# A change to a kernel

A Trainium2 kernel in raw Bass. Each change is traced through the code before it is run; then its result is given, and at the end why.

## The inputs

From the reference program:

~~~python
kernel_name = 'mk_perceiver_d1_seqx_r4_199f71'
~~~

The reference program's inputs, by name, type and shape:

~~~text
x: float32 [32, 64, 512]
ctx_2048: float32 [32, 256, 512]
mask_BxS2_bk0: bool [32, 256]
L0_attn_wq_a_w: float32 [384, 512]
L0_attn_wq_a_b: float32 [384]
L0_attn_q_norm_w: float32 [384]
L0_attn_wq_b_w: float32 [3072, 384]
L0_attn_wq_b_b: float32 [3072]
L0_attn_wkv_a_w: float32 [192, 512]
L0_attn_wkv_a_b: float32 [192]
L0_attn_kv_norm_w: float32 [128]
L0_attn_wkv_b_w: float32 [4096, 128]
L0_attn_wo_w: float32 [512, 2048]
L0_attn_wo_b: float32 [512]
L0_ffn_gate_w: float32 [512, 8]
L0_ffn_up_w: float32 [512, 2048]
L0_ffn_down_w: float32 [2048, 512]
L0_ffn_expert_weight: float32 [512, 512]
L0_ffn_ln_gamma: float32 [512]
L0_ffn_ln_beta: float32 [512]
~~~

## The kernel

This version passes the check below. Parts that the changes do not touch are left out, as marked.

~~~python
from contextlib import ExitStack
import concourse.bass as bass
from concourse import mybir
F32 = mybir.dt.float32
F32R = mybir.dt.float32r
BF16 = mybir.dt.bfloat16
U8 = mybir.dt.uint8
U16 = mybir.dt.uint16
ALU = mybir.AluOpType
ACT = mybir.ActivationFunctionType
AX_X = mybir.AxisListType.X
P = 128
BATCH, SEQ, HID, CTX = 32, 64, 512, 256
TOK = BATCH * SEQ
PAIRS = TOK // P
KH = HID // P
HEADS, QLR, KVLR, NOPE, ROPE, VD = 16, 384, 128, 128, 64, 128
KQ = QLR // P
QKD = NOPE + ROPE
ZW = QLR + KVLR + ROPE
# ... lines 21 to 30 left out
def bcast_rows(ap, rows=P):
    return ap.rearrange("(a d) -> a d", a=1).broadcast_to([rows, ap.shape[0]])
# ... lines 33 to 38 left out
def room(shape, dt=F32):
    n = BYTES[dt]
    for d in shape[1:]:
        n *= d
    return -(-n // 32) * 32
class Area:
    def __init__(self, nc, stage, at, end):
        self.nc, self.stage, self.at, self.end = nc, stage, at, end
    def __call__(self, name, shape, dt=F32):
        t = self.nc.alloc_sbuf_tensor_at(self.stage + "_" + name, shape, dt, offset=self.at)
        self.at += room(shape, dt)
        assert self.at <= self.end, (name, self.at, self.end)
        return t
    def pair(self, name, shape):
        return self(name + "_hi", shape, F32R), self(name + "_lo", shape, F32R)
WQ_COLS = HEADS * QKD
RAW_A, RAW_B = 2 * HEADS * P + KQ * WQ_COLS + 6 * HID, 10 * HID
OVER_X = 10
class Memory:
    def __init__(self, nc):
        def at(name, shape, offset, dt=F32):
            return nc.alloc_sbuf_tensor_at("m_" + name, shape, dt, offset=offset)
        low = -(-nc.sbuf_base // 64) * 64
        base, top = low + 7168, 229344
        self.low = Area(nc, "m", low, base)
        end = top - 2176
        kept = Area(nc, "m", end, top)
        self.vec_rows, self.vec_cols = kept("vec_rows", [VECTORS + HP, P]), kept("vec_cols", [P, VECTORS])
        self.ident = kept("ident", [P, P])
        self.causal = kept("causal", [P, SEQ])
        self.q_bias, self.rope_bias = kept("q_bias", [P, HEADS]), kept("rope_bias", [P, HP])
        self.neg_half, self.eps = kept("neg_half", [P, 4]), kept("eps", [P, 4])
        tile = room([P, HID])
        half = room([P, HEADS * P])
        wq, wvo = room([P, KQ, WQ_COLS]), room([P, HEADS, HID])
        self.raw = at("raw", [P, RAW_A + RAW_B], base)
        self.keys_raw = self.raw[:, 0:HEADS * P].rearrange("p (h c) -> p h c", h=HEADS)
        self.values_raw = self.raw[:, HEADS * P:2 * HEADS * P].rearrange("p (h c) -> p h c", h=HEADS)
        self.wq_raw = self.raw[:, 2 * HEADS * P:2 * HEADS * P + KQ * WQ_COLS].rearrange("p (k n) -> p k n", k=KQ)
        self.out_raw = self.raw[:, 2 * HEADS * P + KQ * WQ_COLS:].rearrange("p (h n) -> p h n", h=HEADS)
        unit = [P, HEADS // 4 * 2 * P]
        self.sc, self.pT_hi = at("sc", unit, base), at("pT_hi", unit, base, F32R)
        self.pT_lo = at("pT_lo", unit, base + room(unit), F32R)
        self.oT_hi = at("oT_hi", [P, HEADS // 4, 4 * P], base + 2 * room(unit), F32R)
        self.wq_lo = at("wq_lo", [P, KQ, WQ_COLS], base + 2 * half, F32R)
        self.wvo_lo = at("wvo_lo", [P, HEADS, HID], base + 2 * half + wq, F32R)
        tail = base + 2 * half + wq + wvo
        self.x_tiles = tail - OVER_X * tile
        ctx = tail + (PAIRS - OVER_X) * tile
        self.loads = Area(nc, "m", tail, ctx)
        self.contexts = Area(nc, "x", ctx, ctx + 8 * KH * tile)
        self.rest = Area(nc, "x", ctx + 8 * KH * tile, end)
        self.wq_hi = at("wq_hi", [P, KQ, WQ_COLS], ctx, F32R)
        self.wvo_hi = at("wvo_hi", [P, HEADS, HID], ctx + wq, F32R)
        a = ctx + wq + wvo
        self.after = (a, end)
        def over(name, shape, offset, dt=F32):
            return nc.alloc_sbuf_tensor_at("f_" + name, shape, dt, offset=offset)
        def weight(name, shape, hi, lo):
            return (over(name + "_hi", shape, hi, F32R), over(name + "_raw", shape, lo), over(name + "_lo", shape, lo, F32R))
        self.up = weight("up", [P, KH, INTER], ctx, base + 2 * half)
        self.down = weight("down", [P, KI, HID], ctx + wq, base + 2 * half + wq)
        up = room([P, KH, INTER])
        quad, part, z_in = 4 * tile, KH // 2 * room([P, 4 * P]), room([P, 4, ZW + ROPE])
        self.x2 = [over("x2_0", [P, 4, HID], tail), over("x2_1", [P, 4, HID], a)]
        self.xn = over("xn", [P, HID], tail + z_in)
        ex = room([P, KH, NEXP + HID])
        ex_at = a + quad
        self.ex = weight("ex", [P, KH, NEXP + HID], ex_at, ex_at + ex)
        self.h = over("h", [P, 2, 512], low)
        start, slots = ex_at + 2 * ex, 6 * tile
        self.hT = ([over(f"hT_hi{n}", [P, 4 * P], start + n * tile, F32R) for n in range(6)],
                   [over(f"hT_lo{n}", [P, 4 * P], base + n * tile, F32R) for n in range(6)])
        self.y = [over("y0", [P, HID], tail + quad), over("y1", [P, HID], base + slots),
                  over("y2", [P, HID], low + 2 * tile), over("y3", [P, HID], base + slots + tile)]
        self.gamma = over("gamma", [P, HID], start + slots)
        self.beta = over("beta", [P, HID], start + slots + tile)
        xnT_hi = over("xnT_hi", [P, KH, 4 * P], start + slots + 2 * tile, F32R)
        assert start + slots + 2 * tile + quad <= end
        at_lo = base + 2 * half + up
        xnT_lo = over("xnT_lo", [P, 2, (ctx + up - at_lo) // 4], at_lo, F32R)
        self.xnT = (xnT_hi, xnT_lo[:, :, 0:part // 4].rearrange("p a (k n) -> p a k n", k=KH // 2))
        free = Area(nc, "f", low + 3 * tile, base)
        self.stats, self.mv = ([free(f"{name}{n}", [P, 4, width]) for n in range(2)] for name, width in (("stats", 6), ("mv", 2)))
        self.ve, self.rstd = ([free(f"{name}{n}", [P, 4]) for n in range(2)] for name in ("ve", "rstd"))
        self.top, self.scale = free("top", [P, 4, 8]), free("scale", [P, 4])
class Banks:
    def __init__(self, nc, ctx):
        (self.turn0, self.free, self.score, self.prob, self.turn1, self.read, self.z0, self.z1) = (
            ctx.enter_context(nc.psum_tensor("b_" + n, [P, 512], F32))
            for n in "turn0 free score prob turn1 read z0 z1".split())
        self.ring = [self.turn0, self.free, self.score, self.prob]
def stage_x(nc, ctx, A, scratch, mem, banks, w):
    sb, pair = mem.rest, mem.rest.pair
    x_all = nc.alloc_sbuf_tensor_at("x_x_all", [P, PAIRS, HID], F32, offset=mem.x_tiles)
    RING = 4
# ... lines 135 to 138 left out
    w_raw = nc.alloc_sbuf_tensor_at("x_w_raw", [P, KH, ZW], F32, offset=sb.at)
# ... lines 140 to 156 left out
    stats = [sb("stats0", [P, 6]), sb("stats1", [P, 6])]
# ... lines 158 to 170 left out
    s = {n: ctx.enter_context(nc.semaphore("x_" + n)) for n in (
# ... lines 172 to 174 left out
        "stats0 var0 eps0 rstd0 shift0 norm0 turned0 xT0 stats1 var1 eps1 rstd1 shift1 norm1 turned1 xT1_hi xT1_lo "
        "scored maxed exped inverted validated p_turned pT "
        "read x1_done z_made z_biased squared q_var q_rstd q_scaled z_parts z_kv z_rope").split()}
# ... lines 178 to 183 left out
    ZH = ZW // 2
    def has(p):
        return 0 <= p < PAIRS
    def slots(slot):
# ... lines 188 to 194 left out
    def sync(sp):
# ... lines 196 to 255 left out
        slots(slot)
        return dict(store_z=store_z, store_x1=store_x1)
    def gpsimd(pool):
# ... lines 259 to 264 left out
        g.affine_select(out=ident[:], in_=ident[:], compare_op=ALU.not_equal, fill=1.0, base=0,
# ... lines 266 to 305 left out
        slots(slot)
        return dict(latent_rstd=latent_rstd, rstd_of=rstd_of, rotate=rotate)
    def scalar(act):
        a = nc.scalar
        flat = "p k n -> p (k n)"
        def norm(k, p, dst, src):
            act.wait_ge(s[f"shift{k}"], p + 1)
            act.wait_ge(s[f"turned{k}"], p)
            a.activation(dst[:], src, ACT.Identity, scale=rstd[k][:], bias=shift[k][:]).then_inc(s[f"norm{k}"], 1)
        def turned0(p):
            act.wait_ge(s["turned0"], p + 1)
            act.wait_ge(s["scored"], p)
            a.copy(xnT0[:].rearrange(flat), b_turn0[:]).then_inc(s["xT0"], 1)
        def turned1_hi(p, par):
# ... lines 320 to 322 left out
            a.copy(xnT1[par][0][:].rearrange(flat), b_turn1[:]).then_inc(s["xT1_hi"], 1)
# ... lines 324 to 328 left out
        def turned_probs(p):
            act.wait_ge(s["p_turned"], p + 1)
            act.wait_ge(s["read"], p)
            a.copy(pT[:].rearrange(flat), b_prob[:, 0:CTX]).then_inc(s["pT"], 1)
# ... lines 333 to 338 left out
        def scale_q(p, par):
            act.wait_ge(s["q_rstd"], p + 1)
            act.wait_ge(s[f"z_stored{par}"], 8 * (p - par))
            a.activation(zbuf[:, par, 0:QLR], zb[:, par, 0:QLR], ACT.Copy, scale=q_rstd[:, 0:1]).then_inc(s["q_scaled"], 1)
# ... lines 343 to 362 left out
        slots(slot)
        return dict(turned_probs=turned_probs, turned1_hi=turned1_hi, squares=squares, scale_q=scale_q,
                    norm1=lambda p: norm(1, p, xn1, x_all[:, p]))
    def vector(dve):
# ... lines 367 to 369 left out
        def split(lo, src, hi, done):
            v.tensor_tensor(lo, src, hi.bitcast(F32), ALU.subtract).then_inc(done, 1)
        def var(k, p, src):
            n = count(dve, held, p + 1)
            v.bn_stats(stats[k][:], src).then_inc(s[f"stats{k}"], 1)
            dve.wait_ge(s["x_loaded0"], 16)
            dve.wait_ge(s[f"shift{k}"], p)
            dve.wait_ge(s[f"stats{k}"], n)
            v.bn_aggr(mean_var[k][:], stats[k][:]).then_inc(s[f"var{k}"], 1)
# ... lines 379 to 386 left out
        def latent_var(p):
            dve.wait_ge(s["q_rstd"], p)
            dve.wait_ge(s["squared"], 2 * (p + 1))
            for n, width in enumerate((QLR, KVLR)):
                v.tensor_scalar(q_var[:, n:n + 1], ssq[:, n:n + 1], 1.0 / width, 1e-6, ALU.mult, ALU.add).then_inc(s["q_var"], 1)
# ... lines 392 to 396 left out
        def turned1_lo(p, par):
# ... lines 398 to 400 left out
            split(xnT1[par][1][:].rearrange(flat), b_turn1[:], xnT1[par][0][:].rearrange(flat), s["xT1_lo"])
# ... lines 402 to 419 left out
        def bias(p, par):
            for n in range(2):
# ... lines 422 to 427 left out
                cols = slice(ZH * n, ZH * n + ZH)
                v.tensor_tensor(zb[:, par, cols], b_z[n][:, 0:ZH], qkv_b[:, cols], ALU.add).then_inc(s["z_biased"], 1)
        def slot(p, par):
# ... lines 431 to 446 left out
            if p == 2:
                dve.wait_ge(s["w_hi"], 1)
                split(w_lo[:].rearrange(flat), w_raw[:].rearrange(flat), w_hi[:].rearrange(flat), s["w_lo"])
# ... lines 450 to 453 left out
        slots(slot)
        return dict(turned1_lo=turned1_lo, latent_var=latent_var, residual=residual,
                    latent_kv=latent_kv, bias=bias)
    def tensor(pe):
# ... lines 458 to 470 left out
        def project(p, par):
# ... lines 472 to 475 left out
            for n in range(2):
                pe.wait_ge(s["z_biased"], 2 * p)
                cols = slice(ZH * n, ZH * n + ZH)
                for k in range(KH):
                    mm = mm3(nc, b_z[n][:, 0:ZH], (xnT1_hi[:, k], xnT1_lo[:, k]), (w_hi[:, k, cols], w_lo[:, k, cols]),
                             k == 0, k == KH - 1)
                mm.then_inc(s["z_made"], 1)
        def score(p):
# ... lines 484 to 490 left out
            for k in range(KH):
                if p == 0 and k % 2 == 0:
                    pe.wait_ge(s[f"ctxT_first{k // 2}"], 16)
                for b in range(2):
                    rows = slice(SEQ * b, SEQ * b + SEQ)
                    mm = t.matmul(b_score[rows, 0:CTX], xnT0[:, k, rows], ctxT[:, p % RING, k, CTX * b:CTX * b + CTX],
                                  start=False, stop=k == KH - 1)
            mm.then_inc(s["scored"], 1)
        def read(p):
# ... lines 500 to 503 left out
            for c in range(chunks):
                for b in range(2):
                    rows = slice(SEQ * b, SEQ * b + SEQ)
                    mm = t.matmul(b_read[rows], pT[:, c, rows], ctx_in[:, p % RING, chunks * b + c],
                                  start=c == 0, stop=c == chunks - 1)
            mm.then_inc(s["read"], 1)
# ... lines 510 to 528 left out
        slots(slot)
        return dict(read=read, project=project, turn1=turn1)
# ... lines 531 to 538 left out
def stage_m(nc, ctx, A, scratch, mem, banks, w, x):
    NP_COLS = HEADS * NOPE
    T4 = 4
    TT = T4 * P
    GROUPS = PAIRS // T4
    HU = 4
    UNITS = HEADS // HU
    PE_COLS = HU * ROPE
    TILES = (2, 3, 0, 1)
    def sem_set(names):
        return {n: ctx.enter_context(nc.semaphore("m_" + n)) for n in names.split()}
    wq_hi, wq_lo, wvo_hi, wvo_lo = mem.wq_hi, mem.wq_lo, mem.wvo_hi, mem.wvo_lo
    q_bias, rope_bias, ident, causal = mem.q_bias, mem.rope_bias, mem.ident, mem.causal
    load, low, sb = mem.loads, mem.low, Area(nc, "m", *mem.after)
    z_in = load("z_in", [P, T4, ZW + ROPE])
    wo_b = load("wo_b", [P, HID])
    by_sin, swapped = low("by_sin", [P, TT]), low("swapped", [P, TT])
    cos, sin = low("cos", [P, SEQ]), low("sin", [P, SEQ])
    HB = T4 * HU
    mx, es, rs = low("mx", [P, HB]), low("es", [P, HB]), low("rs", [P, HB])
    x1 = sb("x1", [P, T4, HID])
    oT_lo = sb("oT_lo", [P, HU, TT], F32R)
    kv_hi, kv_lo = sb.pair("kv", [P, T4, KVLR])
    keys_all = sb("keys", [P, 2, T4, 2, SEQ])
# ... lines 563 to 565 left out
    sc, pT_hi, pT_lo, oT_hi = mem.sc, mem.pT_hi, mem.pT_lo, mem.oT_hi
    HALF = HB * SEQ // 2
    z_t = scratch["z"].rearrange("(g j p) d -> g p j d", j=T4, p=P)
    z_loaded = ctx.enter_context(nc.semaphore("m_z_loaded"))
    def load_z(sp, g):
        sp.dma_start(z_in[:, :, 0:ZW], z_t[g]).then_inc(z_loaded, 16)
        sp.dma_start(z_in[:, :, ZW:ZW + ROPE], z_t[g][:, :, QLR + KVLR:ZW]).then_inc(z_loaded, 16)
    b_q, b_s, b_w, b_r = ([banks.z0, banks.z1], [banks.turn0, banks.free], [banks.score, banks.prob], [banks.turn1, banks.read])
    b_o = [b_q, b_r]
# ... lines 575 to 581 stand in the diff
    def slots(eng, slot):
        for n in range(UNITS):
            slot(0, n, n)
        with eng.Fori(1, GROUPS - 1) as g:
            for n in range(UNITS):
                slot(g, n, g * UNITS + n)
        for n in range(UNITS - 1):
            slot(GROUPS - 1, n, UNITS * (GROUPS - 1) + n)
    def runs(g, n, lag=0):
        if not isinstance(g, int):
            return True
        u = UNITS * g + n - lag
        return 0 <= u < UNITS * GROUPS
    def has_next(g):
        return not isinstance(g, int) or g + 1 < GROUPS
    def sync(sp):
# ... lines 598 to 605 left out
        def store_x2(g):
            sp.wait_ge(s["x2_done"], T4 * UNITS * (g + 1))
            sp.dma_start(x2_t[g], x1[:]).then_inc(s["x2_stored"], 16)
        def swap(u):
            for m in range(HU // 2):
                sp.wait_ge(s["by_sin"], 2 * u + m + 1)
                sp.wait_ge(s["qpe_done"], 2 * u + m)
                for quad in range(4):
                    to, of = slice(32 * quad, 32 * quad + 32), slice(32 * (quad ^ 1), 32 * (quad ^ 1) + 32)
                    sp.dma_start(swapped[to], by_sin[of]).then_inc(s["swapped"], 16)
        def load_x1(g):
            sp.dma_start(x1[:], x1_t[g]).then_inc(s["x1_loaded"], 16)
        def slot(g, n, u, z_read):
            swap(u)
            if n == 0:
                sp.wait_ge(s["kv_lo"], g + 1)
                sp.wait_ge(s["k_turned1"], g + 1)
                if has_next(g):
# ... lines 624 to 626 left out
            if n == 1 and runs(g, n, UNITS):
# ... lines 628 to 630 left out
        def groups(z_read):
            load_x1(0)
            slots(sp, lambda g, n, u: slot(g, n, u, z_read))
        return dict(load_tables=load_tables, first_z=first_z, groups=groups, swap=swap, store_x2=store_x2)
    def gpsimd(pool):
# ... lines 636 to 638 left out
        for half in range(2):
            rows = slice(SEQ * half, SEQ * half + SEQ)
            q.affine_select(out=causal[rows], in_=causal[rows], compare_op=ALU.is_ge, fill=-BIG, base=0,
                            pattern=[[1, SEQ]], channel_multiplier=-1).then_inc(s["consts"], 1)
# ... lines 643 to 652 left out
        def norm(u):
            pool.wait_ge(s["inverted"], u + 1)
            e = sc[:].rearrange("p (n k) -> p n k", k=SEQ)
            q.tensor_tensor(e, e, rs[:].unsqueeze(2).broadcast_to([P, HB, SEQ]), ALU.mult).then_inc(s["normed"], 1)
        def slot(g, n, u):
            if runs(g, n, 1):
# ... lines 659 to 662 left out
        def groups():
            pool.wait_ge(s["tables"], 48)
            slots(pool, slot)
        return dict(groups=groups, rope_add=rope_add, norm=norm)
    def scalar(act):
        a = nc.scalar
        def latent(g, j):
            act.wait_ge(s["zq_turned"], T4 * g + j + 1)
            act.wait_ge(s["q_made"], 4 * UNITS * g)
            act.wait_ge(s["rope_made"], 2 * UNITS * g)
            a.copy(zT_hi[:, :, P * j:P * j + P],
                   b_r[j % 2][:, 0:KQ * P].rearrange("p (k n) -> p k n", k=KQ)).then_inc(s["zq_hi"], 1)
        def keys(g, half, bank):
            act.wait_ge(s[f"k_turned{half}"], g + 1)
            act.wait_ge(s["scored"], UNITS * g)
            a.copy(keys_all[:, :, 2 * half:2 * half + 2].rearrange("p x j b k -> p x (j b k)"),
# ... lines 679 to 685 stand in the diff
            act.wait_ge(s["scored"], u)
            a.activation(qT[:, h], b_q[h % 2][:], ACT.Identity,
                         bias=q_bias[:, HU * n + h:HU * n + h + 1]).then_inc(s["q_done"], 1)
# ... lines 689 to 700 stand in the diff
        def exp(u):
            for half in range(2):
                act.wait_ge(s["shifted"], 2 * u + half + 1)
                a.activation(sc[:, HALF * half:HALF * half + HALF], sc[:, HALF * half:HALF * half + HALF],
                             ACT.Exp, scale=SCALE).then_inc(s["exped"], 1)
        def slot(g, n, u, values_hi):
            head = isinstance(u, int)
            if runs(g, n, 1):
# ... lines 709 to 714 left out
            if n == 3 and has_next(g):
                for j in range(2):
                    latent(g + 1, j)
            if runs(g, n, 1):
# ... lines 719 to 722 left out
            if n == 3 and has_next(g):
                for j in range(2, T4):
                    latent(g + 1, j)
            if runs(g, n, 1):
# ... lines 727 to 729 left out
            if n == 3 and has_next(g):
                for half in range(2):
                    keys(g + 1, half, b_w[half])
        return dict(latent=latent, keys=keys, exp=exp,
                    groups=lambda values_hi: slots(act, lambda g, n, u: slot(g, n, u, values_hi)), q_part=q_part,
                    probs=probs, out=out)
    def vector(dve):
        v = nc.vector
        def split(lo, src, hi, done):
            v.tensor_tensor(lo, src, hi.bitcast(F32), ALU.subtract).then_inc(done, 1)
        def latent(g, j):
            dve.wait_ge(s["zq_hi"], T4 * g + j + 1)
            split(zT_lo[:, :, P * j:P * j + P], b_r[j % 2][:, 0:KQ * P].rearrange("p (k n) -> p k n", k=KQ),
                  zT_hi[:, :, P * j:P * j + P], s["zq_lo"])
        def values(g):
            dve.wait_ge(s["kv_hi"], g + 1)
            split(kv_lo[:], z_in[:, :, QLR:QLR + KVLR], kv_hi[:], s["kv_lo"])
        def rotate(n, u, m):
            def times(table, dst, done):
                v.scalar_tensor_tensor(dst.rearrange("p (b q) -> p b q", q=SEQ),
                                       b_r[m][:].rearrange("p (b q) -> p b q", q=SEQ),
                                       rope_bias[:, HU // 2 * n + m:HU // 2 * n + m + 1],
                                       table[:].unsqueeze(1).broadcast_to([P, 2 * T4, SEQ]), ALU.add, ALU.mult).then_inc(s[done], 1)
            dve.wait_ge(s["rope_made"], 2 * u + m + 1)
            dve.wait_ge(s["swapped"], 64 * (2 * u + m))
            times(sin, by_sin[:], "by_sin")
            dve.wait_ge(s["scored"], u)
            times(cos, qpe[:, m], "by_cos")
        def probs(u):
            for half in range(2):
                dve.wait_ge(s["pT_hi"], 2 * u + half + 1)
                split(pT_lo[:, HALF * half:HALF * half + HALF], b_s[half][:], pT_hi[:, HALF * half:HALF * half + HALF], s["pT_lo"])
        def out(u, half):
            for b in range(2):
                dve.wait_ge(s["oT_hi"], 4 * u + 2 * (1 - half) + b + 1)
                split(oT_lo[:, :, 2 * P * half:2 * P * half + 2 * P].rearrange("p h (j b q) -> p b j h q", j=2, b=2)[:, b],
                      b_o[half][b][:].rearrange("p (j h q) -> p j h q", j=2, h=HU),
                      oT_hi[:, :, 2 * P * half:2 * P * half + 2 * P].rearrange("p h (j b q) -> p b j h q", j=2, b=2)[:, b], s["oT_lo"])
        def mask(u):
            dve.wait_ge(s["scored"], u + 1)
            for h in range(2):
                v.tensor_tensor(sc[:].rearrange("p (n h q) -> p n h q", h=2, q=SEQ)[:, :, h],
                                b_s[h][:].rearrange("p (n q) -> p n q", q=SEQ),
                                causal[:].unsqueeze(1).broadcast_to([P, HB // 2, SEQ]), ALU.add).then_inc(s["masked"], 1)
        def shift(u):
            for half in range(2):
                dve.wait_ge(s["s_turned"], 2 * u + half + 1)
                rows = b_s[half][:].rearrange("p (n k) -> p n k", k=SEQ)
                top = mx[:, HB // 2 * half:HB // 2 * half + HB // 2]
                v.tensor_reduce(top, rows, AX_X, ALU.max).then_inc(s["maxed"], 1)
                dve.wait_ge(s["maxed"], 2 * u + half + 1)
                v.tensor_tensor(sc[:, HALF * half:HALF * half + HALF].rearrange("p (n k) -> p n k", k=SEQ), rows,
                                top.unsqueeze(2).broadcast_to([P, HB // 2, SEQ]), ALU.subtract).then_inc(s["shifted"], 1)
        def invert(u):
            dve.wait_ge(s["exped"], 2 * (u + 1))
            dve.wait_ge(s["normed"], u)
            v.tensor_reduce(es[:], sc[:].rearrange("p (n k) -> p n k", k=SEQ), AX_X, ALU.add).then_inc(s["added"], 1)
            dve.wait_ge(s["added"], u + 1)
            v.reciprocal(rs[:], es[:]).then_inc(s["inverted"], 1)
        def residual(g, u, i):
            dve.wait_ge(s["projected"], T4 * u + i + 1)
            dve.wait_ge(s["x1_biased"], T4 * g + i + 1)
            if not (isinstance(u, int) and u == 0):
                dve.wait_ge(s["x2_done"], T4 * u + i - (T4 - 1))
            v.tensor_tensor(x1[:, TILES[i]], b_w[i % 2][:], x1[:, TILES[i]], ALU.add).then_inc(s["x2_done"], 1)
        def slot(g, n, u, values_lo, first_var):
            head = isinstance(u, int)
            def add(i):
                if runs(g, n, 2):
                    residual(g if n >= 2 else g - 1, u - 2, i)
            if runs(g, n, 1):
# ... lines 801 to 807 left out
            if head and u >= UNITS * GROUPS - 3:
                first_var(2 * (u - UNITS * GROUPS + 3))
            if n == 3 and has_next(g):
                latent(g + 1, 0)
            add(1)
            if n == 3 and has_next(g):
                latent(g + 1, 1)
            if runs(g, n, 1):
# ... lines 816 to 818 left out
                    values_lo(HEADS - w.LATE + j)
            add(2)
            if n == 3 and has_next(g):
                latent(g + 1, 2)
                latent(g + 1, 3)
# ... lines 824 to 833 stand in the diff
            rotate((n + 1) % UNITS, u + 1, 0)
        def groups(values_lo, first_var):
            rotate(0, 0, 0)
            slots(dve, lambda g, n, u: slot(g, n, u, values_lo, first_var))
        def tables():
            dve.wait_ge(s["tables"], 48)
            dve.wait_ge(s["consts"], 2)
        return dict(latent=latent, groups=groups, rotate=rotate, invert=invert, probs=probs, out=out,
                    mask=mask, shift=shift, residual=residual, tables=tables)
    def tensor(pe):
        t_ = nc.tensor
        def turn(dst, src, n):
            for k in range(n):
                last = t_.transpose(dst[:, P * k:P * k + P], src(k), ident[:])
            return last
        def turn_latent(g, j):
            pe.wait_ge(z_loaded, 32 * (g + 1))
            if j < 2:
                pe.wait_ge(s["by_cos"], 2 * UNITS * g)
# ... lines 853 to 855 left out
        def turn_keys(g, half, bank):
            if not (isinstance(g, int) and g == 0):
                pe.wait_ge(s["x2_done"], T4 * (UNITS * g - 2))
            for k in range(2):
                last = turn(bank[:, 2 * P * k:2 * P * (k + 1)],
                            lambda j: z_in[:, 2 * half + j, P * (KQ + k):P * (KQ + k + 1)], 2)
            last.then_inc(s[f"k_turned{half}"], 1)
        def rope_half(g, n, u, m):
            if n == 0:
                pe.wait_ge(s["zq_lo"], T4 * (g + 1))
            if not (isinstance(u, int) and u < 2):
                pe.wait_ge(s["oT_lo"], 4 * (u - 2) + m + 1)
            elif u == 1:
                pe.wait_ge(s["by_cos"], m + 1)
            first = NP_COLS + PE_COLS * n + P * m
            cols = slice(first, first + P)
            for k in range(KQ):
                mm = mm3(nc, b_r[m][:], (wq_hi[:, k, cols], wq_lo[:, k, cols]), (zT_hi[:, k], zT_lo[:, k]), k == 0, k == KQ - 1)
            mm.then_inc(s["rope_made"], 1)
        def turn_scores(u):
            pe.wait_ge(s["masked"], 2 * (u + 1))
            for half in range(2):
                turn(b_s[half], lambda k: sc[:, HALF * half + P * k:HALF * half + P * k + P], HB // 4).then_inc(s["s_turned"], 1)
        def q_unit(g, n, u):
            for h in range(HU):
                if h < 2:
                    if isinstance(u, int) and u == 0:
                        pe.wait_ge(s["k_done"], h + 1)
                    if not (isinstance(u, int) and u < 2):
                        pe.wait_ge(s["oT_lo"], 4 * (u - 2) + 2 + h + 1)
# ... lines 886 to 889 left out
                cols = slice(NOPE * (HU * n + h), NOPE * (HU * n + h) + NOPE)
                for k in range(KQ):
                    mm = mm3(nc, b_q[h % 2][:], (wq_hi[:, k, cols], wq_lo[:, k, cols]), (zT_hi[:, k], zT_lo[:, k]),
                             k == 0, k == KQ - 1)
                mm.then_inc(s["q_made"], 1)
        def turn_probs(u):
            pe.wait_ge(s["normed"], u + 1)
            for half in range(2):
                turn(b_s[half], lambda k: sc[:, HALF * half + P * k:HALF * half + P * k + P], HB // 4).then_inc(s["p_turned"], 1)
        def project(n, u, i):
            pe.wait_ge(s["oT_lo"], 4 * u + (2 if i < 2 else 4))
            pe.wait_ge(s["x2_done"], T4 * u + i - 1 if not isinstance(u, int) or T4 * u + i else 0)
            tok = slice(P * TILES[i], P * TILES[i] + P)
            for h in range(HU):
                head = HU * n + h
                mm = mm3(nc, b_w[i % 2][:], (oT_hi[:, h, tok], oT_lo[:, h, tok]), (wvo_hi[:, head], wvo_lo[:, head]),
                         h == 0, h == HU - 1)
            mm.then_inc(s["projected"], 1)
        def weigh(g, u, half, last=False):
            pe.wait_ge(s["kv_lo"], g + 1)
            if not last:
                pe.wait_ge(s["q_done"], 4 * (u + 2))
                pe.wait_ge(s["by_cos"], 2 * (u + 2))
            pe.wait_ge(s["pT_lo"], 2 * u + half + 1)
            for j in (2 * half, 2 * half + 1):
                cols = slice(HU * SEQ * (j % 2), HU * SEQ * (j % 2 + 1))
                of = slice(HU * SEQ * j, HU * SEQ * (j + 1))
                for n, (kv, p) in enumerate(((kv_hi, pT_lo), (kv_lo, pT_hi), (kv_hi, pT_hi))):
# ... lines 918 to 925 stand in the diff
            pe.wait_ge(s["k_done"], 2 * (g + 1))
            pe.wait_ge(s["pT_lo"], 2 * u)
            out = [bank[:].rearrange("p (j m q) -> p j m q", j=T4, m=HU // 2) for bank in b_s]
            for j in range(T4):
                for h in range(2):
                    for b in range(2):
                        rows, tok = slice(SEQ * b, SEQ * b + SEQ), slice(SEQ * (2 * j + b), SEQ * (2 * j + b) + SEQ)
                        t_.matmul(out[h][rows, j], keys_all[:, 0, j, b], qT[:, h::2, tok], start=j == 0, stop=False)
            for j in range(T4):
                for h in range(2):
                    for b in range(2):
                        rows, of = slice(SEQ * b, SEQ * b + SEQ), slice(SEQ * h, SEQ * h + SEQ)
                        tok = slice(SEQ * (2 * j + b), SEQ * (2 * j + b) + SEQ)
                        mm = t_.matmul(out[h][rows, j], keys_all[of, 1, j, b], qpe[of, :, tok], start=False,
                                       stop=j == T4 - 1)
            mm.then_inc(s["scored"], 1)
        def slot(g, n, u, fill_values):
            def before(lag):
                return (g, n - lag) if n >= lag else (g - 1, n - lag + UNITS)
            def project_tile(i):
                if runs(g, n, 2):
# ... lines 947 to 949 left out
            if n == 0 and runs(g, n, 2):
# ... lines 951 to 957 left out
            if n == 3 and has_next(g):
                turn_latent(g + 1, 0)
            project_tile(1)
            if n == 3 and has_next(g):
                turn_latent(g + 1, 1)
            if runs(g, n, 1):
                turn_probs(u - 1)
            if head and u == 1:
                for j in range(2, w.LATE):
                    fill_values(HEADS - w.LATE + j)
            project_tile(2)
            if n == 3 and has_next(g):
# ... lines 970 to 987 stand in the diff
        return dict(turn_latent=turn_latent, turn_keys=turn_keys, rope_half=rope_half, groups=groups, q_unit=q_unit,
                    project=project, turn_probs=turn_probs, weigh=weigh, scores=scores,
                    turn_scores=turn_scores)
    return dict(sync=sync, gpsimd=gpsimd, scalar=scalar, vector=vector, tensor=tensor, s=s, b_q=b_q,
                ALL=UNITS * GROUPS)
class Weights:
# ... lines 994 to 996 left out
    ROPE_ROUNDS = 2
# ... lines 998 to 1000 left out
    def __init__(self, nc, ctx, A, mem, banks):
# ... lines 1002 to 1004 left out
        self.s = {n: ctx.enter_context(nc.semaphore("w_" + n)) for n in
                  "vec_loaded keys_loaded raw_loaded last_loaded turned cols filled hi lo biased q_bias rope".split()}
# ... lines 1007 to 1014 left out
    def rope_cols(self, n):
        width = HEADS * ROPE // self.ROPE_ROUNDS
        return slice(HEADS * NOPE + width * n, HEADS * NOPE + width * n + width)
# ... lines 1018 to 1033 left out
    def turn_vectors(self, pe):
        pe.wait_ge(self.s["vec_loaded"], 16)
        self.nc.tensor.transpose(self.banks.free[:, 0:VECTORS + HP], self.vec_rows[:],
                                 self.mem.ident[0:VECTORS + HP, 0:VECTORS + HP]).then_inc(self.s["turned"], 1)
    def fill_bias(self, pe, first, behind):
        pe.wait_ge(self.s["keys_loaded"], 16)
        pe.wait_ge(self.s["cols"], 2)
        for j in range(first, behind):
            mm = self.nc.tensor.matmul(self.banks.free[:, j:j + 1], self.mem.keys_raw[:, j], self.b_col[:, j:j + 1],
                                       start=True, stop=True)
        if behind == HEADS:
            mm.then_inc(self.s["biased"], 1)
    def columns(self, dve):
        dve.wait_ge(self.s["turned"], 1)
        self.nc.vector.tensor_copy(self.mem.rope_bias[:], self.banks.free[:, VECTORS:VECTORS + HP]).then_inc(self.s["cols"], 1)
        self.nc.vector.tensor_copy(self.vec_cols[:], self.banks.free[:, 0:VECTORS]).then_inc(self.s["cols"], 1)
    def tensor(self, pe):
        t, s, mem = self.nc.tensor, self.s, self.mem
        def fill_keys(f):
# ... lines 1053 to 1060 left out
            for j in range(self.R):
                mm = t.matmul(self.bank(f)[:, NOPE * j:NOPE * j + NOPE],
                              mem.wq_raw[:, k, NOPE * (first + j):NOPE * (first + j) + NOPE],
                              mem.keys_raw[:, first + j], start=True, stop=True)
            mm.then_inc(s["filled"], 1)
# ... lines 1066 to 1072 left out
    def scalar(self, act):
        a, s, mem = self.nc.scalar, self.s, self.mem
        def keys_hi(f):
            act.wait_ge(s["cols"], 2)
            act.wait_ge(s["filled"], f + 1)
            a.activation(mem.wq_hi[:, f % KQ, self.key_cols(f)], self.bank(f)[:], ACT.Copy,
                         scale=self.q_norm[:, f % KQ:f % KQ + 1]).then_inc(s["hi"], 1)
        def values_hi(j):
            act.wait_ge(s["filled"], self.KEY_FILLS + j + 1)
            a.copy(mem.wvo_hi[:, j], self.bank(self.KEY_FILLS + j)[:]).then_inc(s["hi"], 1)
        return dict(keys_hi=keys_hi, values_hi=values_hi)
    def vector(self, dve):
        v, s, mem = self.nc.vector, self.s, self.mem
        def keys_lo(f):
            dve.wait_ge(s["hi"], f + 1)
            k, cols = f % KQ, self.key_cols(f)
            v.scalar_tensor_tensor(mem.wq_lo[:, k, cols], self.bank(f)[:], self.q_norm[:, k:k + 1], mem.wq_hi[:, k, cols].bitcast(F32),
                                   ALU.mult, ALU.subtract).then_inc(s["lo"], 1)
        def bias():
            dve.wait_ge(s["biased"], 1)
            v.tensor_copy(mem.q_bias[:], self.banks.free[:, 0:HEADS]).then_inc(s["q_bias"], 1)
# ... lines 1094 to 1098 left out
    def gpsimd(self, pool):
        g, s, mem = self.nc.gpsimd, self.s, self.mem
        def rope_scaled(n):
            pool.wait_ge(s["raw_loaded"], 16 * self.RAW_LOADS)
            pool.wait_ge(s["cols"], 2)
# ... lines 1104 to 1114 left out
def stage_f(nc, ctx, A, scratch, out, mem, banks, m):
    T4 = 4
    TT = T4 * P
    GROUPS = PAIRS // T4
    LAST = GROUPS - 1
    HALF = HID // 2
# ... lines 1121 to 1123 left out
    def sem_set(names):
        return {n: ctx.enter_context(nc.semaphore("f_" + n)) for n in names.split()}
# ... lines 1126 to 1132 left out
    stats, mv, ve, rstd, top, scale = mem.stats, mem.mv, mem.ve, mem.rstd, mem.top, mem.scale
    b_u, b_d = [banks.turn1, banks.read], [banks.score, banks.prob, banks.z0, banks.z1]
    b_e, b_g = banks.free, banks.turn0
    b_t = [banks.free, banks.turn0]
    first_t = [banks.free, banks.free, banks.turn1, banks.read]
# ... lines 1138 to 1144 left out
    s = sem_set("x2_loaded0 x2_loaded1 small out_stored0 out_stored1 stats0 var0 eps0 rstd0 norm0 "
                "stats1 var1 eps1 rstd1 scaled1 turned xT_hi xT_lo up relu squared h_hi h_lo "
                "w_hi w_lo expert top sum2 weighted down summed x2_beta out_done")
# ... lines 1148 to 1160 left out
    AT = {name: c for c, name in enumerate(ORDER)}
# ... lines 1162 to 1168 left out
    FLIGHT = 3
    w_loaded = [ctx.enter_context(nc.semaphore(f"f_w_loaded{n}")) for n in range(FLIGHT)]
    loaded_after = [16 * sum(len(chunks[d][3]) for d in range(c % FLIGHT, c + 1, FLIGHT)) for c in range(CHUNKS)]
    def sync(sp):
        def load_x2(g):
# ... lines 1174 to 1180 stand in the diff
                sp.wait_ge(w_loaded[c % FLIGHT], loaded_after[c - FLIGHT])
            for dst, src in chunks[c][3]:
                sp.dma_start(dst, src).then_inc(w_loaded[c % FLIGHT], 16)
        def load_small():
            sp.dma_start(gamma[:], bcast_rows(A["L0_ffn_ln_gamma"])).then_inc(s["small"], 16)
# ... lines 1186 to 1202 left out
    def gpsimd(pool):
        q = nc.gpsimd
        def rsqrt(k, g):
            pool.wait_ge(s[f"var{k}"], T4 * (g + 1))
            q.tensor_tensor(ve[k][:], mv[k][:, :, 1], eps[:], ALU.add).then_inc(s[f"eps{k}"], 1)
            pool.wait_ge(s[f"eps{k}"], g + 1)
            q.tensor_tensor(rstd[k][:], ve[k][:], neg_half[:], ALU.pow).then_inc(s[f"rstd{k}"], 1)
        def rsqrt_last(j):
            pool.wait_ge(s["var1"], T4 * LAST + j + 1)
            q.tensor_tensor(ve[1][:, j:j + 1], mv[1][:, j, 1:2], eps[:, 0:1], ALU.add).then_inc(s["eps1"], 1)
            pool.wait_ge(s["eps1"], LAST + j + 1)
            q.tensor_tensor(rstd[1][:, j:j + 1], ve[1][:, j:j + 1], neg_half[:, 0:1], ALU.pow).then_inc(s["rstd1"], 1)
# ... lines 1215 to 1221 stand in the diff
            q.tensor_tensor(hT_lo[k % 6][:], h[:, k % 2], hT_hi[k % 6][:].bitcast(F32), ALU.subtract).then_inc(s["h_lo"], 1)
        def add_beta(g, j):
            pool.wait_ge(s["small"], 32)
            pool.wait_ge(s["norm0"], T4 * (g + 1))
            q.tensor_tensor(x2[g % 2][:, j], x2[g % 2][:, j], beta[:], ALU.add).then_inc(s["x2_beta"], 1)
# ... lines 1227 to 1242 left out
    def scalar(act):
        a = nc.scalar
        def round_weights(c):
            hi, raw, _, _ = chunks[c]
            if ORDER[c] == "ex":
                act.wait_ge(m["s"]["projected"], 4 * m["ALL"])
            act.wait_ge(w_loaded[c % FLIGHT], loaded_after[c])
            a.copy(hi, raw).then_inc(s["w_hi"], 1)
        def turned(g, j):
# ... lines 1252 to 1255 left out
            a.copy(xnT_hi[:, :, P * j:P * j + P], bank_t(g, j)[:].rearrange("p (k n) -> p k n", k=KH)).then_inc(s["xT_hi"], 1)
# ... lines 1257 to 1262 left out
        def h_round(g, c):
# ... lines 1264 to 1267 left out
            a.copy(hT_hi[k % 6][:], h[:, k % 2]).then_inc(s["h_hi"], 1)
        def weigh(g, j):
# ... lines 1270 to 1272 left out
            a.activation(y[j][:, 0:HALF], b_e[:, NEXP:NEXP + HALF], ACT.Copy, scale=scale[:, j:j + 1]).then_inc(s["weighted"], 1)
            a.activation(y[j][:, HALF:], b_g[:, 0:HALF], ACT.Copy, scale=scale[:, j:j + 1]).then_inc(s["weighted"], 1)
# ... lines 1275 to 1289 left out
    def vector(dve):
        v = nc.vector
        def var(k, g, j, src):
            v.bn_stats(stats[k][:, j], src).then_inc(s[f"stats{k}"], 1)
            dve.wait_ge(s[f"stats{k}"], T4 * g + j + 1)
            v.bn_aggr(mv[k][:, j], stats[k][:, j]).then_inc(s[f"var{k}"], 1)
# ... lines 1296 to 1298 left out
        def norm0(g, j):
# ... lines 1300 to 1302 left out
            v.tensor_scalar(xn[:], x2[g % 2][:, j], mv[0][:, j, 0:1], rstd[0][:, j:j + 1],
# ... lines 1304 to 1317 left out
        def gate(g, j):
            dve.wait_ge(s["expert"], T4 * g + j + 1)
            v.max(top[:, j], b_e[:, 0:NEXP]).then_inc(s["top"], 1)
            dve.wait_ge(s["top"], T4 * g + j + 1)
            if g:
                dve.wait_ge(s["weighted"], 2 * T4 * g)
            v.tensor_tensor(scale[:, j:j + 1], top[:, j, 0:1], top[:, j, 1:2], ALU.add).then_inc(s["sum2"], 1)
# ... lines 1325 to 1332 left out
        def scale_gamma(g, j):
            dve.wait_ge(s["small"], 32)
            dve.wait_ge(s["var1"], T4 * g + j + 1)
            v.scalar_tensor_tensor(y[j][:], y[j][:], mv[1][:, j, 0:1], gamma[:], ALU.subtract, ALU.mult).then_inc(s["scaled1"], 1)
# ... lines 1337 to 1374 left out
    def tensor(pe):
# ... lines 1376 to 1385 left out
        def up(g, c):
# ... lines 1387 to 1393 left out
            cols = slice(P * c, P * c + P)
            for n in range(KH):
                mm = mm3(nc, bank_u(k)[:], (up_hi[:, n, cols], up_lo[:, n, cols]),
                         (xnT_hi[:, n], xnT_lo[:, n // 2, n % 2]), n == 0, n == KH - 1)
            mm.then_inc(s["up"], 1)
        def expert(g, j):
# ... lines 1400 to 1403 left out
            cols = slice(P * j, P * j + P)
            for k in range(KH):
                mm3(nc, b_e[:, 0:NEXP + HALF], (xnT_hi[:, k, cols], xnT_lo[:, k // 2, k % 2, cols]),
                    (ex_hi[:, k, 0:NEXP + HALF], ex_lo[:, k, 0:NEXP + HALF]), k == 0, k == KH - 1)
            for k in range(KH):
                mm = mm3(nc, b_g[:, 0:HALF], (xnT_hi[:, k, cols], xnT_lo[:, k // 2, k % 2, cols]),
                         (ex_hi[:, k, NEXP + HALF:], ex_lo[:, k, NEXP + HALF:]), k == 0, k == KH - 1)
            mm.then_inc(s["expert"], 1)
        def down(g, c, j):
            slot = (KI * g + c) % 6
            cols = slice(P * j, P * j + P)
            return mm3(nc, b_d[j][:], (hT_hi[slot][:, cols], hT_lo[slot][:, cols]), (down_hi[:, c], down_lo[:, c]),
                       c == 0, c == KI - 1)
        def down_step(g, c):
            if g == 0 and c % PART == 0:
                pe.wait_ge(s["w_lo"], AT[f"down{c // PART}"] + 1)
            if g == 0 and c == 0:
                pe.wait_ge(m["s"]["x2_done"], 4 * m["ALL"])
            pe.wait_ge(s["h_lo"], KI * g + c + 1)
            for j in range(T4):
                if g and c == 0:
                    pe.wait_ge(s["summed"], T4 * (g - 1) + j + 1)
                mm = down(g, c, j)
            mm.then_inc(s["down"], 1)
# ... lines 1428 to 1433 left out
        def tail(g):
            if g == 0:
                pe.wait_ge(s["w_lo"], AT["down3"] + 1)
            for j in range(T4):
                if g < LAST:
                    turn(g + 1, j)
                for c in range(KI - LAG, KI):
                    if j == 0:
                        pe.wait_ge(s["h_lo"], KI * g + c + 1)
                    mm = down(g, c, j)
                mm.then_inc(s["down"], 1)
# ... lines 1445 to 1451 left out
def program(nc, A, scratch, out):
    with ExitStack() as ctx:
# ... lines 1454 to 1584 left out
        def _(dve):
# ... lines 1586 to 1644 left out
            m["mask"](U)
# ... lines 1646 to 1672 left out
        def _(pe):
# ... lines 1674 to 1693 left out
            for half in range(2):
                m["turn_keys"](0, half, M["b_q"][half])
# ... lines 1696 to 1701 left out
            m["rope_half"](0, 0, 0, 0)
            m["rope_half"](0, 0, 0, 1)
# ... lines 1704 to 1723 left out
            m["scores"](G, U)
            m["project"](2, U - 1, 0)
            m["turn_scores"](U)
# ... lines 1727 to 1743 left out
def rope_tables():
    import numpy as np
    inv = (1.0 / np.float32(10000.0) ** (np.arange(0, ROPE, 2, dtype=np.float32) / np.float32(ROPE))).astype(np.float32)
    f = np.arange(SEQ, dtype=np.float32)[:, None] * inv[None, :]
# ... lines 1748 to 1753 left out
def picks():
    import numpy as np
    one = 0x3F80
    rows = np.zeros((BATCH, TOK), np.uint16)
    rows[np.arange(TOK) // SEQ, np.arange(TOK)] = one
    return rows
def laid_out(inputs):
# ... lines 1761 to 1766 left out
    rows = np.concatenate([inputs["L0_attn_wq_a_b"], inputs["L0_attn_wkv_a_b"], inputs["L0_attn_kv_norm_w"]])
    return {
        "small": np.concatenate([np.concatenate([np.concatenate(rope_tables(), 1)] * 2, 0), np.tile(rows, (P, 1))], 1),
# ... lines 1770 to 1780 left out
def kernel(**inputs):
# ... lines 1782 to 1791 left out
    out = nc.dram_tensor("out_dram", (BATCH, SEQ, HID), F32, kind="ExternalOutput").ap()
# ... lines 1793 to 1797 left out
~~~

## The check

Each version is built for the chip and then run in the instruction-level simulator with its race detector on. The run must end, and the outputs must be finite and agree with the reference within bounds. A version can fail by a data race, a semaphore race, a deadlock, NaN or inf, wrong values, a read of memory that it has not written, or a refusal by the build. The simulator fills memory that was never written with NaN and refuses most reads of bytes that still belong to an earlier tile.

## Change 1, to the kernel above

~~~diff
--- before.py
+++ after.py
@@ -575,7 +575,7 @@
     s = sem_set("x1_loaded x1_biased tables x2_stored setup consts "
                 "zq_turned zq_hi zq_lo k_turned0 k_turned1 k_done kv_hi kv_lo rope_made by_sin swapped by_cos "
                 "qpe_done q_made q_done scored masked s_turned maxed shifted exped added inverted normed p_turned pT_hi pT_lo "
-                "pv oT_hi oT_lo projected x2_done")
+                "pv0 pv1 oT_hi oT_lo projected x2_done")
     x1_t = scratch["x1"].rearrange("(g j p) d -> g p j d", j=T4, p=P)
     x2_t = scratch["x2"].rearrange("(g j p) d -> g p j d", j=T4, p=P)
     SCALE = float(QKD) ** -0.5
@@ -679,7 +679,8 @@
                    bank[:].rearrange("p (x n) -> p x n", x=2)).then_inc(s["k_done"], 1)
         def values(g):
             act.wait_ge(z_loaded, 32 * (g + 1))
-            act.wait_ge(s["pv"], UNITS * g)
+            act.wait_ge(s["pv0"], UNITS * g)
+            act.wait_ge(s["pv1"], UNITS * g)
             a.copy(kv_hi[:], z_in[:, :, QLR:QLR + KVLR]).then_inc(s["kv_hi"], 1)
         def q_part(n, u, h):
             act.wait_ge(s["q_made"], 4 * u + h + 1)
@@ -689,12 +690,13 @@
         def probs(u):
             for half in range(2):
                 act.wait_ge(s["p_turned"], 2 * u + half + 1)
-                act.wait_ge(s["pv"], u)
+                act.wait_ge(s["pv0"], u)
+                act.wait_ge(s["pv1"], u)
                 a.copy(pT_hi[:, HALF * half:HALF * half + HALF], b_s[half][:]).then_inc(s["pT_hi"], 1)
         def out(u):
-            act.wait_ge(s["pv"], u + 1)
             act.wait_ge(s["projected"], T4 * u)
             for half in (1, 0):
+                act.wait_ge(s[f"pv{half}"], u + 1)
                 for b in range(2):
                     a.copy(oT_hi[:, :, 2 * P * half:2 * P * half + 2 * P].rearrange("p h (j b q) -> p b j h q", j=2, b=2)[:, b],
                            b_o[half][b][:].rearrange("p (j h q) -> p j h q", j=2, h=HU)).then_inc(s["oT_hi"], 1)
@@ -824,10 +826,9 @@
             add(3)
             if head and u >= UNITS * GROUPS - 3:
                 first_var(2 * (u - UNITS * GROUPS + 3) + 1)
+            mask(u)
             if runs(g, n, 1):
                 out(u - 1, 1)
-            mask(u)
-            if runs(g, n, 1):
                 out(u - 1, 0)
             if n == 0:
                 values(g)
@@ -918,8 +919,7 @@
                     for b in range(2):
                         rows = slice(SEQ * b, SEQ * b + SEQ)
                         mm = t_.matmul(b_o[j // 2][b][:, cols], kv[rows, j], p[rows, of], start=n == 0, stop=n == 2)
-            if half:
-                mm.then_inc(s["pv"], 1)
+            mm.then_inc(s[f"pv{half}"], 1)
         def scores(g, u):
             pe.wait_ge(s["q_done"], 4 * (u + 1))
             pe.wait_ge(s["qpe_done"], 2 * (u + 1))
@@ -970,18 +970,21 @@
                 turn_latent(g + 1, 2)
                 turn_latent(g + 1, 3)
             project_tile(3)
+            scores(g, u)
+            ahead = (g, n + 1) if n < 3 else (g + 1, 0)
             if runs(g, n, 1):
                 if n == 3 and has_next(g):
                     pe.wait_ge(s["zq_lo"], T4 * (g + 2))
-                for half in range(2):
+                for half in (1, 0):
                     weigh(before(1)[0], u - 1, half)
-            scores(g, u)
-            if n == 3 and has_next(g):
-                for half in range(2):
-                    turn_keys(g + 1, half, b_w[half])
-            ahead = (g, n + 1) if n < 3 else (g + 1, 0)
-            rope_half(*ahead, u + 1, 0)
-            turn_scores(u)
+                if n == 3 and has_next(g):
+                    for half in range(2):
+                        turn_keys(g + 1, half, b_w[half])
+                turn_scores(u)
+                rope_half(*ahead, u + 1, 0)
+            else:
+                rope_half(*ahead, u + 1, 0)
+                turn_scores(u)
             rope_half(*ahead, u + 1, 1)
         def groups(fill_values):
             slots(pe, lambda g, n, u: slot(g, n, u, fill_values))
@@ -1174,7 +1177,8 @@
             sp.dma_start(x2[g % 2][:], x2_t[g]).then_inc(s[f"x2_loaded{g % 2}"], 16)
         def load_weights(c):
             if ORDER[c] == "ex":
-                sp.wait_ge(m["s"]["pv"], m["ALL"])
+                sp.wait_ge(m["s"]["pv0"], m["ALL"])
+                sp.wait_ge(m["s"]["pv1"], m["ALL"])
             if ORDER[c].startswith("down"):
                 sp.wait_ge(m["s"]["projected"], 4 * (m["ALL"] - DOWN_CHUNKS + int(ORDER[c][4:]) + 1))
             if c >= FLIGHT:
@@ -1215,7 +1219,8 @@
         def low_part(g, c):
             k = KI * g + c
             if k == 0:
-                pool.wait_ge(m["s"]["pv"], m["ALL"])
+                pool.wait_ge(m["s"]["pv0"], m["ALL"])
+                pool.wait_ge(m["s"]["pv1"], m["ALL"])
             if k == 4:
                 pool.wait_ge(m["s"]["projected"], 4 * m["ALL"])
             pool.wait_ge(s["h_hi"], k + 1)
~~~

### Trace

**Step 1. The diff in order.**
- Names: `pv` becomes `pv0 pv1`, one semaphore more.
- ACT `values(g)` waits for both at `UNITS * g`.
- ACT `probs(u)` waits for both at `u`. ACT `out(u)` waits for `pv{half}` at `u + 1` inside `for half in (1, 0)`.
- DVE slot: `mask(u)` moves in front of `out(u - 1, 1)`.
- PE `weigh`: each half increments its own semaphore.
- PE slot: `scores(g, u)` moves in front of `weigh`; the halves run 1, 0; `turn_keys` moves inside the `runs` branch; `turn_scores(u)` moves in front of `rope_half(..., 0)`, except where no unit precedes.
- stage_f SP and Pool wait for both at `ALL` (4 groups × 4 units = 16).

**Step 2. Do the two counters count the same units?** `weigh` runs once per unit and half, so after unit u both equal u+1. In `weigh`, `mm` is the last matmul of the half (j = 2·half+1, n = 2, b = 1). The Trainium skill's TensorE page says MATMULs start and complete in program order, so this increment covers both b banks of the half. Only PE increments each name. After unit 15 both are 16, which meets `m["ALL"]`. Whether an unprinted line still names `pv` is not visible; every printed use has been renamed.

**Step 3. Does `scores(u)` overwrite live scores or probabilities?** It writes `b_s` (turn0, free). Their last readers are ACT `probs(u-1)` and the DVE split. `pe.wait_ge(s["pT_lo"], 2 * u)` requires both splits of u-1, and each split waits for `pT_hi`, so both engines have finished. At u=1 the value is 2, and at u=14 it is 28. The move does not weaken that wait. `weigh(u-1)` afterwards reads `pT_hi/pT_lo` in SBUF, which `scores` does not touch.

**Step 4. Can `scores(u)` now wait on something that only `out(u-1)` releases?** It needs `q_done` 4(u+1), `qpe_done` 2(u+1), `k_done` 2(g+1).
- `q_done`: the old `weigh(u-1)` already waited for `4 * ((u-1) + 2)` = 4(u+1) before raising `pv`, and ACT's `out(u-1)` waited for `pv`. So ACT had to issue `q_part(u)` before `out(u-1)`.
- `qpe_done`: the same old wait on `by_cos` 2(u+1) puts both rotations of u before `out(u-1)`. `swap(u)` stands at the head of SP's slot and needs `by_sin`. SP's blocking wait for `kv_lo` g+1 in slot 4g is met at the end of DVE slot 4g, before it matters in slot 4g+1. Pool's exact issue order is left out; its `norm(u-1)` is needed for `pT_lo` anyway, and nothing printed ties Pool to `out(u-1)`.
- `k_done` for g+1 comes from ACT `keys`, in slot (g,3), one slot before use.

**Step 5. DVE reordering.** `mask(u)` waits for `scored` u+1. Earlier on the queue are `probs(u-1)` and `add(0..3)`. `add(3)` needs `projected` from `project_tile(3)`, which PE issues before `scores`. So DVE reaches `mask(u)` without needing `weigh(u-1)`. Then `out(u-1,1)` needs `oT_hi` 4(u-1)+1, from ACT after `pv1` ≥ u; PE issues `weigh` right after `scores`, independent of `mask`. In the opposite order (old DVE, new PE) there would be a delay, but here the orders agree. `mask` overwrites `sc`, last read by `turn_probs(u-1)`; that precedes `scores(u)` on PE and completes in order before `scored`.

**Step 6. `weigh` with half 1 first.** Half 1 writes `b_r` (turn1, read), half 0 writes `b_q` (z0, z1). At slot u the argument is u-1: `by_cos` ≥ 2(u+1) frees both `b_r` banks from `rotate(u)`, and `q_done` ≥ 4(u+1) frees `b_q`. `pT_lo` ≥ 2u for half 1 covers half 0 as well. At n=3 `turn_latent` also used `b_r`; `zq_lo` ≥ T4(g+2) still stands before the first half, and its split follows ACT's copy. No bank is written early.

**Step 7. Readers of the outputs.** ACT at half 1 reads `b_r` after `pv1`, while PE may be writing `b_q`: different banks, so the collision that the PSUM page warns of does not arise. ACT reads `b_q` only after `pv0`. DVE waits for `4 * u + 2 * (1 - half) + b + 1`: half 1 gets +1, +2, half 0 gets +3, +4, matching ACT's order. `project` with TILES (2,3,0,1) needs +2 for the tiles of half 1, then +4; the DVE order keeps half 1 first.

**Step 8. `turn_scores` before `rope_half` 0.** PE waits for `masked` 2(u+1); DVE gives it before `out(u-1,1)`. Next, `rope_half(u+1, 0)` writes `b_r[0]` and waits for `oT_lo` 4(u-1)+1, which DVE supplies next from `out(u-1,1)`, b=0. Half m=1 needs +2. Trips:
- u=0: the else branch runs; `by_cos` ≥ 1 is met by `rotate(0,0,0)`.
- u=1: `oT_lo` ≥ 1, from `out(0,1)`.
- u=14: `oT_lo` ≥ 53 = 4·13+1.

DVE's final `rotate(u+1, 0)` needs `rope_made` 2(u+1)+1, which comes after. No cycle appears.

**Step 9. `turn_keys` inside the branch.** `runs(g,3,1)` holds at u=3 and in the loop, so none is lost. It writes `b_w` and waits for `x2_done` 4(4(g+1)-2) = 16g+8; `residual` of unit 4g+1 tile 3 makes it exactly 16g+8, issued before `mask`. ACT `keys(g+1)` rewrites `keys_all` after `scored` 4(g+1), which `scores(4g+3)`, already issued, supplies.

**Step 10. Overwrites of kv and pT.** `values(g)` waits for both counters at 4g, so `weigh(4g-1)` in slot (g,0) has finished. `kv_lo` follows `kv_hi`. `probs(u)` waits for both at u before overwriting `pT_hi`; the `pT_lo` split follows `pT_hi`.
`oT_hi` is rewritten after `projected` T4·(u-1), by which time `project(u-2)` has read it.

**Step 11. Epilogue, unit 15.** Its `weigh` calls are left out. Printed `scores(G,U)` is followed directly by `project(2, U-1, 0)`. With halves in either order there, ACT waits for each half by name, so its reads remain safe, and raising the half's own name per call keeps the totals. One more semaphore cannot be totalled from the printed lists.

**Step 12. Weighing.** The riskiest access is `rope_half(u+1, 0)` writing `b_r[0]`, now issued after `weigh` half 1 and `turn_scores`; `pe.wait_ge(s["oT_lo"], 4 * (u - 2) + m + 1)` closes it. The riskiest order is DVE's `mask` before `out`, and it agrees with PE's `scores` before `weigh`. No fault was found in the printed lines; the remaining doubt is in the unprinted epilogue and Pool slot. The forecast is that the version will pass.

Verdict before the run: it passes the check (chance of passing: 87 in 100).

### Result

The version read memory that it had not written, or went out of bounds.

~~~text
RuntimeError: Attempt to read data for sbuf tensor m_pT_hi_59 (id: 16) accessed memory that's potentially conflicting with
  - m_sc_58 (line 60, 
~~~

## Trying a fix

The message, cut after `m_sc_58 (line 60,`, says that a read of `m_pT_hi_59` met bytes since taken over by `m_sc`. `self.sc` and `self.pT_hi` are both placed at `base` with shape `unit`. `mask(u)` writes `sc` after only `scored` u + 1. Formerly PE issued `weigh(u-1)` before `scores(u)`, so that count also proved its reads of `pT_hi` finished. Moving `scores(g, u)` ahead removed that proof: DVE can mask unit u while PE still reads the probabilities of u-1. Step 5 considered only `turn_probs` as a reader of `sc`. Both mask writes stride over both halves, so the repair must order them after both halves of `weigh(u-1)`. Separate storage has no room: `sc`/`pT_hi`, `pT_lo` and `oT_hi` fill the 16384 bytes up to `wq_lo`.

~~~diff
--- before.py
+++ after.py
@@ -770,4 +770,6 @@
         def mask(u):
             dve.wait_ge(s["scored"], u + 1)
+            dve.wait_ge(s["pv0"], u)
+            dve.wait_ge(s["pv1"], u)
             for h in range(2):
                 v.tensor_tensor(sc[:].rearrange("p (n h q) -> p n h q", h=2, q=SEQ)[:, :, h],
~~~

At slot u both counters reach u only after `weigh(u-1)`, whose inputs DVE supplies before `mask(u)`: `kv_lo`, `pT_lo`, `by_cos` and, at n == 3, `zq_lo`. PE waits for `masked` only after both halves, so no cycle arises. At u=0 the waits are for zero. In the epilogue `project(2, U-1, 0)` directly follows `scores(G, U)`, so `weigh(U-1)` must stand earlier. The remaining risk is a second fault of the reordering, hidden in lines left out. Chance of passing: 86 in 100.

The patched version passed the check.

The run confirms that holding `mask(u)` for both halves of `weigh(u-1)` cures the fault; the patched version was not run on a chip. It gives up the overlap of mask and weigh. "Separate storage has no room" is too wide: the count covers only the bytes from `base` to `wq_lo`. Masking each half of `sc` after its own counter might keep some overlap (untried). The forecast's epilogue order is inferred from left-out lines, and so are the places of `probs(u-1)` and of the rotation with m = 1 ahead of `mask(u)` in DVE's slot.

## Why change 1 failed

The deciding rule is the code's own overlay: a write to `sc` must follow the last read of `pT_hi`. Before the change that order came from PE's queue, since the Trainium skill's TensorE page says that MATMULs complete in program order, and from `out(u-1, 1)`, whose wait on `oT_hi` had followed `pv`.

A chip could be harmed too: the overview page calls unsynchronised access to the same memory a real hazard, and scores could replace probabilities (not run).

The trace in hindsight. Step 5 went wrong: "`mask` overwrites `sc`, last read by `turn_probs(u-1)`". It followed the name `sc` and assumed that the name owned its bytes.

Step 3 stopped just short: it noted that `weigh(u-1)` reads `pT_hi` after the move, but asked only whether `scores` touches it, not whether the `mask` that `scores` releases does. Step 10 checked `pT_hi` only against its own writer, `probs`.

Step 12 therefore named the wrong riskiest access; the `oT_lo` wait closes the bank `b_r[0]` and does nothing for `pT_hi`. It also cleared `mask` before `out` because that order agrees with `scores` before `weigh`. That agreement helps against a deadlock, but it is the very order that lets `mask` write before `weigh` has read. The patched version keeps both orders and adds the missing waits.

To carry over. When a change issues a signalling block ahead of a reading block on one engine, list what that signal releases and compare those writes with the delayed reads by byte offset, including tensors laid at one `offset`, not by tensor name.
